# A change to a kernel

A Trainium2 kernel in raw Bass. Each change is traced through the code before it is run; then its result is given, and at the end why.

## The inputs

From the reference program:

~~~python
kernel_name = 'mk_decoder_preln_d1_seqx_r2_9cd521'
~~~

The reference program's inputs, by name, type and shape:

~~~text
x: float32 [2, 2048, 512]
ctx_1024: float32 [2, 77, 512]
mask_BxS2_ik0: int32 [2, 77]
L0_attn_Wq: float32 [1024, 512]
L0_attn_Wk: float32 [1024, 512]
L0_attn_Wv: float32 [1024, 512]
L0_attn_Wo: float32 [512, 1024]
L0_attn_rel_bias: float32 [32, 16]
L0_xattn_Wq: float32 [512, 512]
L0_xattn_bq: float32 [512]
L0_xattn_Wk: float32 [512, 512]
L0_xattn_bk: float32 [512]
L0_xattn_Wv: float32 [512, 512]
L0_xattn_bv: float32 [512]
L0_xattn_Wo: float32 [512, 512]
L0_xattn_bo: float32 [512]
L0_ffn_routing_token: float32 [512]
L0_ffn_gamma_light: float32 [512]
L0_ffn_w1_light: float32 [512, 256]
L0_ffn_b1_light: float32 [256]
L0_ffn_w2_light: float32 [256, 512]
L0_ffn_b2_light: float32 [512]
L0_ffn_gamma_heavy: float32 [512]
L0_ffn_w1_heavy: float32 [512, 2048]
L0_ffn_b1_heavy: float32 [2048]
L0_ffn_w2_heavy: float32 [2048, 512]
L0_ffn_b2_heavy: float32 [512]
~~~

## The kernel

This version passes the check below. Parts that the changes do not touch are left out, as marked.

~~~python
from contextlib import ExitStack
import concourse.bass as bass
from concourse import mybir
F32 = mybir.dt.float32
F32R = mybir.dt.float32r
I32 = mybir.dt.int32
U32 = mybir.dt.uint32
ALU = mybir.AluOpType
ACT = mybir.ActivationFunctionType
AX = mybir.AxisListType
P = 128
NB, S, D = 2, 2048, 512
H, DK = 16, 64
INNER = H * DK
KT = D // P
NT = S // P
BUCKETS, MAX_DIST = 32, 128
EPS = 1e-5
NH = NB * H
QW = 1024
QBLK = S // QW
STEPS = QBLK * NT
GROUPS = STEPS // 2
HALF_GROUPS = GROUPS // QBLK
NEAR = 3 * P
# ... lines 26 to 28 left out
BLOCKS = S // 512
LOOKBACK = 2 * P
def near_columns(step):
    qb, kt = divmod(step, NT)
    first = (kt - 1) * P
    a = max(first, qb * QW, 0)
    b = min(first + NEAR, (qb + 1) * QW)
    return (a - qb * QW, b - qb * QW, a - first) if a < b else None
def segments(step):
    qb, kt = divmod(step, NT)
    near = near_columns(step)
    if near is None:
        return [(0, QW, "after" if kt * P < qb * QW else "before")]
    a, b, _ = near
    parts = [(0, a, "before"), (b, QW, "after"), (a, b, "near")]
    return [p for p in parts if p[0] < p[1]]
NEAR_STEPS = [s for s in range(STEPS) if near_columns(s)]
N_NEAR = len(NEAR_STEPS)
PROJ_GROUPS = {4 * tb + 1 + i: (tb, i) for tb in range(BLOCKS) for i in range(3)}
# ... lines 48 to 58 stand in the diff
        return 0, NT - 1 - LAST_MAX + g
    return 1, g - FIRST_MAX
def attention(nc, io, scr):
    with ExitStack() as c:
        def sb(name, shape, dt=F32):
            return c.enter_context(nc.sbuf_tensor(name, shape, dt))
# ... lines 65 to 67 left out
        xn_lo = sb("xn_lo", [P, KT, S], F32R)
        stacks = sb("stacks", [P, 2, 4, S], F32R)
        QA, KA, QB, KX = range(4)
        first_keys = sb("first_keys", [P, 2, LOOKBACK], F32R)
# ... lines 72 to 78 stand in the diff
        near_bias = sb("near_bias", [P, 2, NEAR])
        near_s = sb("near_s", [P, 2, NEAR])
        far_bias = sb("far_bias", [P, 2, 4])
# ... lines 82 to 85 left out
        sums = sb("sums", [P, 512])
        stats = sb("stats", [P, 2, 6])
        moments = sb("moments", [P, 2, 2])
        rstd = sb("rstd", [P, 2, 2])
        expo = sb("expo", [P, 1])
        ident = sb("ident", [P, P])
# ... lines 92 to 99 stand in the diff
        x_in = c_q[:, 0:2 * D].rearrange("p (a d) -> p a d", d=D)
        xn = c_q[:, 2 * D:4 * D].rearrange("p (a d) -> p a d", d=D)
        v_out = c_k[:, :].rearrange("p (a n) -> p a n", n=INNER)
        bucket = c_d[0:BUCKETS, 0:RT]
        rtab = c_d[0:H, RT:2 * RT]
        wv_in = probs[:, :, :].rearrange("p a (b n) -> p (a b) n", n=1024)
        wv_hi = stacks[:, 1, 0:2, :].rearrange("p a (b n) -> p (a b) n", n=1024)
        wv_lo = stacks[:, 0, 0:2, :].rearrange("p a (b n) -> p (a b) n", n=1024)
        ps = c.enter_context(nc.psum_tensor("ps", [P, 8, 512], F32))
        SC, PV, PB, MX = 0, 4, 5, 6
# ... lines 110 to 117 stand in the diff
        s["xn_stored"] = tuple(sem(f"a_xn_stored_{q}") for q in range(NT // 4))
        s["xn_ready"] = tuple(sem(f"a_xn_ready_{q}") for q in range(BLOCKS))
        block = c.enter_context(nc.Block())
        x_rows = io["x"].rearrange("b (t p) d -> (b t) p d", p=P)
        scr_v = scr["v"].rearrange("b h p t e -> (b h) p t e")
        scr_ctx = scr["ctx"].rearrange("b h e s -> (b h) e s")
        def past(engine, name, value):
            if not isinstance(value, int) or value > 0:
                engine.wait_ge(name, value)
        def heads(engine, head):
# ... lines 128 to 130 left out
            with engine.Fori(0, NH // 2 - 2) as j:
                head(j * 2 + 1, j, 1)
                head(j * 2 + 2, j + 1, 0)
            for n in range(NH - 3, NH):
                head(n, n // 2, n % 2)
        def parts(n):
            inside = not isinstance(n, int)
            carry = inside or n > 0
            own = inside or n >= 0
            nxt = inside or -1 <= n < NH - 1
            prep = inside or n < NH - 2
            return carry, own, nxt, prep
        def has_max(n, g):
            _, own, nxt, _ = parts(n)
            return own if g <= LAST_MAX else nxt
        @block.gpsimd
        def _(pool):
            pool.memset(ones[:], 1.0)
            pool.memset(expo[:], -0.5)
            pool.memset(ident[:], 0.0).then_inc(s["zeros"], 1)
            for side in range(2):
                pool.memset(stacks[0:64, side, QB, :].bitcast(F32), 0.0)
                pool.memset(first_keys[0:64, side, :].bitcast(F32), 0.0).then_inc(s["zeros"], 1)
            pool.wait_ge(s["zeros"], 3)
# ... lines 155 to 163 left out
            def head(n, k, side):
                carry, own, nxt, prep = parts(n)
                if prep:
                    pool.wait_ge(s["w_hi"], n + 3)
                    pool.tensor_tensor(w_lo[:], w_in[:], w_hi[:].bitcast(F32), ALU.subtract).then_inc(s["w_split"], 1)
                if not own:
                    return
                for st in range(STEPS):
# ... lines 172 to 174 left out
                    pool.wait_ge(s["exped"], n * STEPS + st + 1)
                    pr = probs[:, st % PT_RING, :]
                    if kt == 1:
                        past(pool, s["sum_out"], 2 * n + qb - 1)
                        pool.tensor_tensor(acc[:, qb, :], probs[:, (st - 1) % PT_RING, :], pr, ALU.add).then_inc(s["summed"], 2)
                    else:
                        pool.wait_ge(s["summed"], n * STEPS + st)
                        pool.tensor_tensor(acc[:, qb, :], acc[:, qb, :], pr, ALU.add).then_inc(s["summed"], 1)
            heads(pool, head)
        @block.sync
        def _(sp):
# ... lines 186 to 190 left out
            for n in s["xn_stored"] + s["vstored"]:
                sp.sem_inc(n, 1)
            def store_rows(group):
                cols = slice(group * 512, (group + 1) * 512)
                sp.wait_ge(s["xlo"], group * 4 + 4)
                sp.dma_start(scr["xn"][0][:, :, cols], xn_hi[:, :, cols].bitcast(F32)).then_inc(s["xn_stored"][group], 16)
                sp.dma_start(scr["xn"][1][:, :, cols], xn_lo[:, :, cols].bitcast(F32)).then_inc(s["xn_stored"][group], 16)
# ... lines 198 to 208 left out
            sp.dma_start(scr["rtab"], rtab).then_inc(s["bias_stored"], 16)
            sp.dma_start(scr["rconst"], rconst[:]).then_inc(s["bias_stored"], 16)
            sp.wait_ge(s["bias_stored"], 32)
            sp.dma_start(scr["near"], bass.AP(scr["rtab_h"], P - 1, [[RT, H], [-1, P], [1, NEAR]])).then_inc(s["near_tab"], 16)
            norms(1, 0)
            sp.wait_ge(s["near_tab"], 16)
            for side in range(2):
                sp.wait_ge(s["vstored"][side], NB * 16 * NT // 2 + 1)
            for q in range(BLOCKS):
# ... lines 218 to 225 stand in the diff
                    cols = slice(tb * 512, (tb + 1) * 512)
                    sp.wait_ge(s["k_hi"], 4 * m + tb + 1)
                    sp.wait_ge(s["step_lo"], 4 * m + tb + 1)
                    sp.dma_start(stacks[:, side, KX, cols].bitcast(F32), c_k[:, cols]).then_inc(s["fill_max"], 16)
                    sp.dma_start(stacks[:, side, QA, cols].bitcast(F32), c_q[:, cols]).then_inc(s["fill_max"], 16)
                for tb in range(BLOCKS):
                    cols = slice(tb * 512, (tb + 1) * 512)
                    own = slice(LOOKBACK + tb * 512, LOOKBACK + (tb + 1) * 512)
                    for half in range(2):
# ... lines 235 to 240 stand in the diff
                    q0 = qb * QW + half * 512
                    sp.dma_start(scr_ctx[n, :, q0:q0 + 512], ctx_out[64 * half:64 * half + 64, :]).then_inc(s["ctx_stored"], 16)
            def xn_block(tb, reload):
                if reload:
                    cols = slice(tb * 512, (tb + 1) * 512)
                    sp.wait_ge(s["proj"], 4 * H - BLOCKS + tb + 1)
                    sp.dma_start(xn_hi[:, :, cols].bitcast(F32), scr["xn"][0][:, :, cols]).then_inc(s["xn_ready"][tb], 16)
                    sp.dma_start(xn_lo[:, :, cols].bitcast(F32), scr["xn"][1][:, :, cols]).then_inc(s["xn_ready"][tb], 16)
                else:
                    sp.sem_inc(s["xn_ready"][tb], 32)
            def head(n, side, h_next=None, h_weights=None, reload=False):
                carry, own, nxt, prep = parts(n)
                if nxt:
                    fill(n + 1, 1 - side)
                    past(sp, s["pved"], n * STEPS)
                    sp.dma_start(v_head[:, 1 - side, :, :], scr_v[n + 1]).then_inc(s["v_in"][1 - side], 16)
                    sp.dma_start(near_bias[:, 1 - side, :], scr["near"][h_next]).then_inc(s["near_in"][1 - side], 16)
                    sp.dma_start(far_bias[:, 1 - side, :], scr["rconst"][h_next].partition_broadcast(P)).then_inc(s["far_in"][1 - side], 16)
                if h_weights is not None:
                    sp.wait_ge(s["w_split"], n + 3)
                    sp.dma_start(w_in[:], io["wqk"][h_weights]).then_inc(s["w_in"], 16)
                    xn_block(0, reload)
                if own:
                    guard(n, side, 1)
# ... lines 265 to 276 stand in the diff
            head(-2, 0, None, 1)
            head(-1, 1, 0, 2)
            head(0, 0, 1, 3)
# ... lines 280 to 288 left out
                head(n, 0, j * 2 + 1, j * 2 + 3)
                head(n + 1, 1, j * 2 + 2, j * 2 + 4)
            head(NH - 4, 0, H - 3, H - 1)
# ... lines 292 to 297 stand in the diff
        def _(pe):
            pe.wait_ge(s["consts_in"], 48)
            pe.matmul(ps[0:H, MX, :], rb_in[:], bucket, start=True, stop=True).then_inc(s["bias_mm"], 1)
# ... lines 301 to 304 left out
            with pe.Fori(0, NB) as b:
                def turn(t):
# ... lines 307 to 310 left out
                    for k in range(KT):
                        mm = pe.transpose(ps[:, t % 2, k * P:(k + 1) * P], xn[:, t % 2, k * P:(k + 1) * P], ident[:])
# ... lines 313 to 327 left out
                for t in range(NT + 1):
                    if t < NT:
                        turn(t)
                    if t >= 1:
# ... lines 332 to 347 stand in the diff
                for a in range(PIECE * piece, PIECE * (piece + 1)):
                    kk, wi, xi = TERMS[a]
                    mm = pe.matmul(ps[:, PB, :], w[wi][:, kk, :], xs[xi][:, kk, tb * 512:(tb + 1) * 512],
                                   start=a == 0, stop=a == len(TERMS) - 1)
                if piece == 2:
                    mm.then_inc(s["proj"], 1)
            def max_half(n, side, g, pair, i):
                late, qt = max_tile(g)
                m, mside = (n + 1, 1 - side) if late else (n, side)
                if i == 0:
                    if late and g == FIRST_MAX and pair == 0:
                        pe.wait_ge(s["fill_max"], FILLS_MAX * (m + 1))
                    past(pe, s["max_done"], NT * 2 * m + 2 * qt + pair)
# ... lines 361 to 363 left out
                if i == 1:
                    mm.then_inc(s["maxed"], 1)
            def score(side, st, half, kind):
                qb, kt = divmod(st, NT)
                keys = slice(kt * P, (kt + 1) * P)
                q = slice(qb * QW + half * 512, qb * QW + half * 512 + 512)
                out = ps[:, SC + 2 * (st % 2) + half, :]
                if kind == "first":
                    return pe.matmul(out, first_keys[:, side, keys], stacks[:, side, QB, q], start=True, stop=True)
                if kind == "high":
                    return pe.matmul(out, stacks[:, side, KA, keys], stacks[:, side, QA, q], start=False, stop=True, skip_group_check=True)
                return pe.matmul(out, stacks[64:128, side, KX, keys], stacks[64:128, side, QB, q], start=False, stop=True, skip_group_check=True)
            def row_tiles(n, side, g, which, own, base):
# ... lines 377 to 381 left out
                if base and which == 1:
                    mm.then_inc(s["scored"], 1)
            def value(n, k, side, st):
# ... lines 385 to 387 left out
                if kt == 0:
                    past(pe, s["ctx_raw"], 2 * n + qb)
                for half in range(2):
                    mm = pe.matmul(ps[64 * half:64 * half + 64, PV, :], v_head[:, side, kt, :],
# ... lines 392 to 398 stand in the diff
            def head(n, k, side):
                carry, own, nxt, prep = parts(n)
                for g in range(GROUPS):
                    start = g % HALF_GROUPS == 0
                    if own:
                        past(pe, s["exped"], n * STEPS + 2 * g - 1)
                        if g == 0:
                            pe.wait_ge(s["fill_score"], FILLS_SCORE * (n + 1))
                        if start:
                            pe.wait_ge(s["neg_in"], 16 * (2 * n + g // HALF_GROUPS + 1))
                    row_tiles(n, side, g, 0, own, own and not start)
                    for which in range(2):
                        if not own:
                            continue
                        if which == 1:
                            past(pe, s["exped"], n * STEPS + 2 * g)
                        st = 2 * g + which
                        if start:
                            for half in range(2):
                                score(side, st, half, "first")
                        for half in range(2):
                            mm = score(side, st, half, "high")
                        if start or which == 0:
# ... lines 422 to 436 stand in the diff
                        value(n, k, side, 2 * g - 1)
                    elif carry and g == 0:
                        value(n - 1, None, 1 - side, STEPS - 2)
                        value(n - 1, None, 1 - side, STEPS - 1)
                    if g in SUM_GROUPS:
# ... lines 442 to 456 stand in the diff
            act.copy(rtab, ps[0:H, MX, :]).then_inc(s["bias_table"], 1)
            act.wait_ge(s["wv_in"], 16)
            act.copy(wv_hi, wv_in).then_inc(s["wv_hi"], 1)
            with act.Fori(0, NB) as b:
                def hi(t):
# ... lines 462 to 465 left out
                    act.copy(xn_hi[:, :, t * P:(t + 1) * P], ps[:, t % 2, :].rearrange("p (k n) -> p k n", k=KT)).then_inc(s["xhi"], 1)
                def vout(t):
                    g = b * NT + t
                    act.wait_ge(s["vstored"][t % 2], b * (8 * NT) + 16 * (t // 2) + 1)
                    for half in range(2):
                        act.wait_ge(s["vps"], 2 * g + half + 1)
                        act.copy(v_out[:, t % 2, half * 512:(half + 1) * 512], ps[:, 2 + (2 * t + half) % 4, :]).then_inc(s["vout"], 1)
                def store(t):
                    act.wait_ge(s["vout"], (b * NT + t) * 2 + 2)
                    act.dma_start(scr["v"][1 - b, :, :, t, :].rearrange("h p e -> p h e"),
# ... lines 476 to 480 left out
                        vout(t - 1)
                        store(t - 1)
            def split_w(m):
# ... lines 484 to 501 stand in the diff
                act.copy(sums[:], ps[:, PB, :]).then_inc(s["sum_out"], 1)
            def values_out(n, qb):
                act.wait_ge(s["pved"], n * STEPS + NT * (qb + 1))
                past(act, s["ctx_stored"], 32 * (2 * n + qb))
                act.copy(ctx_out[:], ps[:, PV, :]).then_inc(s["ctx_raw"], 1)
            def exp(n, k, side, st):
                act.wait_ge(s["scored"], n * STEPS + st + 1)
                if st == 0:
                    act.wait_ge(s["far_in"][side], k * 16 + 16)
                past(act, s["pved"], n * STEPS + st - PT_RING + 1)
                past(act, s["summed"], n * STEPS + st - PT_RING + 1)
                sc = ps[:, SC + 2 * (st % 2):SC + 2 * (st % 2) + 2, :].rearrange("p a n -> p (a n)")
                if st in NEAR_STEPS:
                    act.wait_ge(s["biased"], n * N_NEAR + NEAR_STEPS.index(st) + 1)
                for a, z, which in segments(st):
                    if which == "near":
                        ins = act.activation(probs[:, st % PT_RING, a:z], near_s[:, st % 2, 0:z - a], ACT.Exp)
                    else:
                        bias = {"before": far_bias[:, side, 1:2], "after": far_bias[:, side, 0:1]}[which]
                        ins = act.activation(probs[:, st % PT_RING, a:z], sc[:, a:z], ACT.Exp, bias=bias)
                ins.then_inc(s["exped"], 1)
# ... lines 523 to 534 stand in the diff
                            step_hi(n + 2, tb)
                        if tb == BLOCKS - 1 and nxt:
# ... lines 537 to 542 stand in the diff
                        values_out(n, 0)
                    if g in SUM_GROUPS:
                        qb = SUM_GROUPS[g]
                        if own if qb == 0 else carry:
                            sums_out(n if qb == 0 else n - 1, qb)
            heads(act, head)
            values_out(NH - 1, 1)
            sums_out(NH - 1, 1)
        @block.vector
        def _(dve):
# ... lines 553 to 557 left out
            dve.tensor_tensor(wv_lo, wv_in, wv_hi.bitcast(F32), ALU.subtract).then_inc(s["wv_lo"], 1)
            with dve.Fori(0, NB) as b:
                def stat(t):
# ... lines 561 to 564 left out
                    dve.sem_inc(s["held"], 1)
# ... lines 566 to 568 left out
                def norm(t):
# ... lines 570 to 573 left out
                    dve.tensor_scalar(xn[:, t % 2, :], x_in[:, t % 2, :], moments[:, t % 2, 0:1], rstd[:, t % 2, 1:2],
                                      ALU.subtract, ALU.mult).then_inc(s["xn"], 1)
                def lo(t):
                    g = b * NT + t
                    dve.wait_ge(s["xhi"], g + 1)
                    dve.tensor_tensor(xn_lo[:, :, t * P:(t + 1) * P], ps[:, t % 2, :].rearrange("p (k n) -> p k n", k=KT),
                                      xn_hi[:, :, t * P:(t + 1) * P].bitcast(F32), ALU.subtract).then_inc(s["xlo"], 1)
# ... lines 581 to 590 left out
            dve.memset(c_d[64:128, 0:LOOKBACK], 0.0).then_inc(s["lead"], 1)
            dve.wait_ge(s["lead"], 1)
            def largest(n, side, g, pair):
# ... lines 594 to 596 left out
                dve.wait_ge(s["maxed"], at + 1)
                dve.tensor_reduce(maxes[:, qt, pair:pair + 1], ps[:, MX:MX + 2, :], AX.XY, ALU.max).then_inc(s["max_done"], 1)
            def guards(m, k, side, half):
                q = slice(half * 8, half * 8 + 8)
                dve.wait_ge(s["max_done"], NT * 2 * m + NT * (half + 1))
                dve.tensor_reduce(max_q[:, q], maxes[:, q, :], AX.X, ALU.max).then_inc(s["neg1"], 1)
# ... lines 603 to 612 stand in the diff
                a, z, j0 = near_columns(st)
                dve.wait_ge(s["scored"], n * STEPS + st + 1)
                if st == 0:
# ... lines 616 to 679 stand in the diff
    return [x for v in s.values() for x in (v if isinstance(v, tuple) else (v,))]
TB = 4
NTILES = NB * NT
# ... lines 683 to 690 left out
def middle(nc, io, scr, out):
    with ExitStack() as c:
        def sb(name, shape, dt=F32):
            return c.enter_context(nc.sbuf_tensor("m_" + name, shape, dt))
# ... lines 695 to 713 left out
        ctx = sb("ctx", [P, 2, INNER // P, P])
# ... lines 715 to 733 left out
        ident = sb("ident", [P, P])
        ps = c.enter_context(nc.psum_tensor("m_ps", [P, 8, 512], F32))
# ... lines 736 to 766 left out
        def _(sp):
# ... lines 768 to 770 left out
            sp.dma_start(mask_i[:], io["mask"].partition_broadcast(P)).then_inc(s["weights_kv"], 16)
            sp.dma_start(bv[:], io["bv"].partition_broadcast(CL)).then_inc(s["weights_kv"], 16)
            for t in range(2):
                sp.dma_start(ctx[:, t, :, :], scr_ctx[0, t]).then_inc(s["ctx_in"][t], 16)
# ... lines 775 to 777 left out
            for dst, name in ROWS_1:
                sp.dma_start(dst[:], io[name].partition_broadcast(P)).then_inc(s["weights_1"], 16)
            for dst, name in LOADS_2:
                sp.dma_start(dst[:], io[name]).then_inc(s["weights_2"], 16)
            for dst, name in ROWS_2:
                sp.dma_start(dst[:], io[name].partition_broadcast(P)).then_inc(s["weights_2"], 16)
            def iteration(j, a, here, last=False):
                side = a % 2
                if here(0) and not last:
                    sp.wait_ge(s["ctx_lo"], j + 1)
                    sp.dma_start(ctx[:, side, :, :], scr_ctx[(j + 2) // NT, (j + 2) % NT]).then_inc(s["ctx_in"][side], 16)
                if here(2):
                    sp.wait_ge(s["r3"], j - 1)
                    sp.dma_start(scr_r3[j - 2], r3[:, side, :]).then_inc(s["r3_stored"][side], 16)
                    if a == 1:
                        sp.dma_start(scr["s"][(j - 5) // TB], sdot[:]).then_inc(s["s_stored"], 16)
# ... lines 794 to 811 left out
        def _(pool):
            pool.memset(expo[:], -0.5)
            pool.memset(k2[:], 0.0).then_inc(s["zero"], 1)
            pool.memset(ident[:], 0.0).then_inc(s["zero"], 1)
# ... lines 816 to 827 left out
            def iteration(j, a, here):
                if here(0):
                    pool.wait_ge(s["ctx_hi"], j + 1)
                    pool.tensor_tensor(ctx_lo[:, a % 2, :, :], ctx[:, a % 2, :, :], ctx_hi[:, a % 2, :, :].bitcast(F32), ALU.subtract).then_inc(s["ctx_lo"], 1)
                if a == 2 and here(2):
                    pool.wait_ge(s["v2"], NB)
                    if known(j - 2):
                        pool.wait_ge(s["o2mm"], j - 2)
                        pool.sem_inc(s["held_pool"], 1)
# ... lines 837 to 967 left out
        def _(act):
# ... lines 969 to 978 left out
            act.copy(wo_hi[:], wo[:]).then_inc(s["wo_hi"], 1)
            def iteration(j, a, here):
                if here(0):
# ... lines 982 to 984 left out
                    act.copy(ctx_hi[:, a % 2, :, :], ctx[:, a % 2, :, :]).then_inc(s["ctx_hi"], 1)
                if here(2):
                    for m in range(CM):
# ... lines 988 to 990 left out
                        act.copy(pt[:, HPT * m:HPT * (m + 1), :], ps[0:CL, TP + m % 2, :].rearrange("p (k n) -> p k n", n=P)).then_inc(s["pt"], 1)
# ... lines 992 to 995 left out
                if here(2):
# ... lines 997 to 999 left out
                    act.copy(o2[:], ps[:, PV, :].rearrange("p (m n) -> p m n", n=P)).then_inc(s["o2"], 1)
# ... lines 1001 to 1030 left out
        def _(dve):
# ... lines 1032 to 1044 left out
                dve.sem_inc(s["held"], 1)
# ... lines 1046 to 1048 left out
            def iteration(j, a, here):
# ... lines 1050 to 1077 left out
                if here(2):
# ... lines 1079 to 1103 left out
                    dve.tensor_scalar(r3[:, a % 2, :], xn3[:, a % 2, :], sq[:, 1:2], float(D) ** 0.5, ALU.mult, ALU.mult).then_inc(s["r3"], 1)
# ... lines 1105 to 1121 left out
def routed(nc, io, scr, out, index):
    with ExitStack() as c:
        def sb(name, shape, dt=F32):
            return c.enter_context(nc.sbuf_tensor("r_" + name, shape, dt))
# ... lines 1126 to 1143 left out
        rows = sb("rows", [P, S])
# ... lines 1145 to 1147 left out
        own = sb("own", [P, P])
        edge_own, edge = sb("edge_own", [P, NB]), sb("edge", [P, NB])
        over, tie, pick = (sb(n, [P, NB, NT]) for n in ("over", "tie", "pick"))
        run, place, zeros = (sb(n, [P, NB, NT]) for n in ("run", "place", "zeros"))
# ... lines 1152 to 1160 left out
        ident, ones = sb("ident", [P, P]), sb("ones", [P, P])
        ps = c.enter_context(nc.psum_tensor("r_ps", [P, 8, 512], F32))
# ... lines 1163 to 1172 left out
        def spread(ap):
            return ap.unsqueeze(2).to_broadcast([P, NB, NT])
        @block.sync
        def _(sp):
            for b in range(NB):
                sp.dma_start(s_max[:, b, 0:NT].rearrange("p (q t) -> p q t", t=TB),
                             scr["s"].rearrange("(b q) p t -> b p q t", b=NB)[b]).then_inc(s["s_in"], 16)
            for dst, name in LOADS:
                sp.dma_start(dst[:], io[name]).then_inc(s["weights"], 16)
            for dst, name in ROWS:
                sp.dma_start(dst[:], io[name].partition_broadcast(P)).then_inc(s["weights"], 16)
        @block.gpsimd
        def _(pool):
            pool.memset(ones[:], 1.0)
            pool.memset(zeros[:], 0.0)
            pool.memset(ident[:], 0.0).then_inc(s["zero"], 1)
# ... lines 1189 to 1193 left out
            for b in range(NB):
                pool.wait_ge(s["index"], b + 1)
                for t in range(HT):
                    pool.indirect_dma_start(r3[:, b, t, :], None, scr["r3"], bass.IndirectOffsetOnAxis(index[b][t][:, 0:1], 0)).then_inc(s["gathered"][b], 16)
# ... lines 1198 to 1205 left out
        def _(pe):
# ... lines 1207 to 1218 left out
            for lv in range(LEVELS):
                pe.wait_ge(s["en"], lv + 1)
                pe.matmul(ps[:, 0, 0:1], own[:], enough[:], start=True, stop=True).then_inc(s["en_mm"], 1)
# ... lines 1222 to 1269 left out
        def _(act):
# ... lines 1271 to 1280 left out
            act.copy(rows[:], ps[:, 4:8, :].rearrange("p a n -> p (a n)")).then_inc(s["bcr"], 1)
            act.wait_ge(s["weights"], N_LOADS)
            for b in range(NB):
                for t in range(HT):
                    act.wait_ge(s["tr"], HT * b + t + 1)
                    act.copy(turned[:, :, t * P:(t + 1) * P], ps[:, t % 2, :].rearrange("p (k n) -> p k n", k=KT)).then_inc(s["trt"], 1)
# ... lines 1287 to 1290 left out
        def _(dve):
# ... lines 1292 to 1301 left out
            with dve.Fori(0, N_ITERS // UNROLL) as r:
                for i in (r * UNROLL + u for u in range(UNROLL)):
                    dve.tensor_tensor(low[:], s_max[:], neg_a[:].unsqueeze(2).to_broadcast([P, NB, NT + 1]), ALU.min).then_inc(s["low"], 1)
                    dve.wait_ge(s["low"], i + 1)
                    dve.tensor_tensor(dif[:], low[:, :, 0:NT], spread(low[:, :, NT]), ALU.subtract).then_inc(s["dif"], 1)
# ... lines 1307 to 1309 left out
                    dve.scalar_tensor_tensor(neg_a[:], logs[:], ROUTE_EPS, low[:, :, NT], ALU.mult, ALU.add).then_inc(s["neg_a"], 1)
                    dve.wait_ge(s["neg_a"], i + 1)
                dve.sem_inc(s["m3"], 1)
            dve.tensor_tensor(low[:, :, 0:NT], s_max[:, :, 0:NT], spread(neg_a[:]), ALU.subtract).then_inc(s["kept"], 1)
# ... lines 1314 to 1319 left out
            dve.tensor_tensor(score[:], ex[:], kept[:], ALU.mult).then_inc(s["score"], 1)
            dve.wait_ge(s["score"], 1)
            dve.tensor_scalar(weight[:], score[:], -1.0, 1.0, ALU.mult, ALU.add).then_inc(s["w"], 1)
# ... lines 1323 to 1327 left out
            for lv in range(LEVELS):
# ... lines 1329 to 1338 left out
                dve.tensor_scalar(found[:], ps[:, 0, 0:1], 1.0, -1.0, ALU.mult, ALU.add).then_inc(s["f1"], 1)
# ... lines 1340 to 1344 left out
            for b in range(NB):
                first = slice(b * P // NB, b * P // NB + 1)
# ... lines 1347 to 1352 left out
            dve.tensor_tensor(tie[:], score[:], spread(edge[:]), ALU.is_equal).then_inc(s["over"], 1)
# ... lines 1354 to 1360 left out
            dve.tensor_tensor(place[:], run[:], tot(2), ALU.subtract).then_inc(s["r2"], 1)
# ... lines 1362 to 1364 left out
            dve.tensor_tensor(place[:], run[:], spread(need[:]), ALU.add).then_inc(s["r3s"], 1)
# ... lines 1366 to 1368 left out
            dve.tensor_tensor(place[:], run[:], tie[:], ALU.mult).then_inc(s["r3s"], 1)
# ... lines 1370 to 1377 left out
            dve.tensor_tensor(place[:], run[:], tot(4), ALU.subtract).then_inc(s["p1"], 1)
# ... lines 1379 to 1381 left out
            dve.tensor_tensor(place[:], run[:], pick[:], ALU.mult).then_inc(s["p2"], 1)
# ... lines 1383 to 1399 left out
            for k in range(KT):
                ins = dve.tensor_scalar(w1[:, k, :], w1[:, k, :], gamma[:, k:k + 1], None, ALU.mult)
            ins.then_inc(s["gam"], 1)
            for b in range(NB):
                dve.wait_ge(s["y_in"][b], 16 * HT)
                for t in range(HT):
# ... lines 1406 to 1409 left out
                    dve.scalar_tensor_tensor(y[:, b, t, :], r3[:, b, t, :], picked[:, b, t, 1:2], y[:, b, t, :], ALU.mult, ALU.add).then_inc(s["y"], 1)
# ... lines 1411 to 1413 left out
def program(nc, io, out):
    scr = {}
    index = [[nc.alloc_sbuf_tensor(f"index{b}{t}", [P, 1], I32) for t in range(HT)] for b in range(NB)]
    rt = nc.dram_tensor("scr_rtab", (H, RT), F32, kind="Internal")
    scr["rtab_h"] = rt
    scr["rtab"] = rt.ap()
    scr["rconst"] = nc.dram_tensor("scr_rconst", (H, 4), F32, kind="Internal").ap()
    scr["near"] = nc.dram_tensor("scr_near", (H, P, NEAR), F32, kind="Internal").ap()
# ... lines 1422 to 1427 stand in the diff
    clear(nc, middle(nc, io, scr, out))
    routed(nc, io, scr, out, index)
def kernel(**inputs):
# ... lines 1431 to 1481 left out
    half = BUCKETS // 2
# ... lines 1483 to 1488 left out
~~~

## The check

Each version is built for the chip and then run in the instruction-level simulator with its race detector on. The run must end, and the outputs must be finite and agree with the reference within bounds. A version can fail by a data race, a semaphore race, a deadlock, NaN or inf, wrong values, a read of memory that it has not written, or a refusal by the build. The simulator fills memory that was never written with NaN and refuses most reads of bytes that still belong to an earlier tile.

## Change 1, to the kernel above

~~~diff
--- before.py
+++ after.py
@@ -48,11 +48,10 @@
 EVAC_GROUPS = {4 * tb + 3: tb for tb in range(BLOCKS)}
 SPLIT_GROUPS = {4 * (tb + 1) % GROUPS: tb for tb in range(BLOCKS)}
 FIRST_MAX, LAST_MAX = 3, 2
-TURN_GROUPS = {12: 0, 4: 1}
 SUM_GROUPS = {12: 0, 4: 1}
-RECIP_GROUPS = {13: (0, 0), 14: (0, 2), 5: (1, 0), 6: (1, 2)}
-PIECES = 4
-PIECE_COLS = 512 // PIECES
+RECIP_GROUPS = {13: 0, 5: 1}
+CONTEXT_GROUPS = {14: 0, 6: 1}
+PART = 2 * 512 // P
 FILLS_MAX, FILLS_SCORE = 16 * 2 * BLOCKS, 16 * (3 * BLOCKS + 1)
 def max_tile(g):
     if g <= LAST_MAX:
@@ -72,7 +71,6 @@
         c_q = sb("c_q", [P, S])
         c_k = sb("c_k", [P, S])
         c_d = sb("c_d", [P, LOOKBACK + S])
-        dk = sb("dk", [64, 512])
         v_head = sb("v_head", [P, 2, NT, DK])
         probs = sb("probs", [P, PT_RING, QW])
         acc = sb("acc", [P, QBLK, QW])
@@ -92,8 +90,9 @@
         ones = sb("ones", [P, DK])
         maxes = sb("maxes", [P, NT, 2])
         max_q = sb("max_q", [P, NT])
-        neg_max = sb("neg_max", [P, NT])
-        neg_row = sb("neg_row", [NT // 2, 2, P], F32R)
+        neg_max = sb("neg_max", [P, NT], F32R)
+        part = sb("part", [P, PART])
+        part_inv = sb("part_inv", [P, PART])
         rb_in = sb("rb_in", [BUCKETS, H])
         rb_t = sb("rb_t", [H, BUCKETS])
         rconst = sb("rconst", [H, 4])
@@ -110,8 +109,9 @@
         names = """const_ready consts_in bias_table bias_mm bias_stored wv_in wv_hi wv_lo stat
             moment rstd1 rstd2 xn turned xhi xlo vps vout w_in w_hi w_split
             proj q_hi k_own k_hi q_lo step step_hi step_lo fill_max fill_score
-            maxed max_done neg1 turn_in turn_done neg_ready neg_in
-            scored biased exped summed pved summ sum_out recip ctx_raw ctx near_tab held ctx_stored zeros lead""".split()
+            maxed max_done neg1 neg_ready neg_stored neg_in
+            scored biased exped summed pved summ sum_out spread recip recip_stored recip_in
+            ctx_raw ctx near_tab held ctx_stored zeros lead""".split()
         s = {n: sem("a_" + n) for n in names}
         for n in ("x_in", "vstored", "v_in", "near_in", "far_in"):
             s[n] = (sem(f"a_{n}_0"), sem(f"a_{n}_1"))
@@ -218,8 +218,12 @@
                 sp.sem_inc(s["xn_ready"][q], 32)
             def guard(m, side, half):
                 sp.wait_ge(s["neg_ready"], 2 * m + half + 1)
+                sp.sem_inc(s["held"], 1)
+                past(sp, s["neg_in"], 16 * (2 * m + half))
+                sp.dma_start(scr["neg"][half].rearrange("(p t) -> p t", p=P), neg_max[:, half * 8:half * 8 + 8].bitcast(F32)).then_inc(s["neg_stored"], 16)
+                sp.wait_ge(s["neg_stored"], 32 * m + 16 * half + 16)
                 sp.dma_start(stacks[0:1, side, QB, half * QW:(half + 1) * QW].bitcast(F32).rearrange("o (t p) -> o t p", p=P),
-                             neg_row[:, half, :].bitcast(F32)).then_inc(s["neg_in"], 16)
+                             scr["neg"][half].rearrange("(o p t) -> o t p", o=1, p=P), allow_slow_non_contiguous=True).then_inc(s["neg_in"], 16)
             def fill(m, side):
                 past(sp, s["scored"], (m - 1) * STEPS)
                 for tb in range(BLOCKS):
@@ -235,6 +239,19 @@
                         sp.dma_start(stacks[64 * half:64 * half + 64, side, KA, cols].bitcast(F32), c_d[0:64, own]).then_inc(s["fill_score"], 16)
                     sp.dma_start(stacks[64:128, side, QB, cols].bitcast(F32), c_q[0:64, cols]).then_inc(s["fill_score"], 16)
                 sp.dma_start(first_keys[64:128, side, :].bitcast(F32), c_k[64:128, 0:LOOKBACK]).then_inc(s["fill_score"], 16)
+            def divisors(n, qb):
+                sp.wait_ge(s["sum_out"], 2 * n + qb + 1)
+                for half in range(2):
+                    rows = slice(64 * half, 64 * half + 64)
+                    sp.dma_start(part[rows, :], sums[64 * half:64 * half + 1, :].rearrange("o (p c) -> o p c", c=PART)).then_inc(s["spread"], 16)
+                sp.wait_ge(s["recip"], 2 * n + qb + 1)
+                sp.sem_inc(s["held"], 1)
+                past(sp, s["recip_in"], 64 * n + 32 * qb)
+                sp.dma_start(scr["inv"][qb].rearrange("(p c) -> p c", c=PART), part_inv[:]).then_inc(s["recip_stored"], 16)
+                sp.wait_ge(s["recip_stored"], 32 * n + 16 * qb + 16)
+                for half in range(2):
+                    sp.dma_start(sums[64 * half:64 * half + 64, :],
+                                 scr["inv"][qb, half * 512:(half + 1) * 512].partition_broadcast(64)).then_inc(s["recip_in"], 16)
             def store_ctx(n, qb):
                 sp.wait_ge(s["ctx"], 2 * n + qb + 1)
                 for half in range(2):
@@ -265,12 +282,14 @@
                 if h_weights is not None:
                     xn_block(1, reload)
                 if carry:
+                    divisors(n - 1, 1)
                     store_ctx(n - 1, 1)
                 if h_weights is not None:
                     xn_block(2, reload)
                 if nxt:
                     guard(n + 1, 1 - side, 0)
                 if own:
+                    divisors(n, 0)
                     store_ctx(n, 0)
                 if h_weights is not None:
                     xn_block(3, reload)
@@ -292,6 +311,7 @@
             head(NH - 3, 1, H - 2)
             head(NH - 2, 0, H - 1)
             head(NH - 1, 1)
+            divisors(NH - 1, 1)
             store_ctx(NH - 1, 1)
             sp.wait_ge(s["ctx_stored"], NH * QBLK * 32)
         @block.tensor
@@ -332,16 +352,11 @@
                         values(t - 1)
             def project(m, tb, piece):
                 if piece == 0:
-                    past(pe, s["k_hi"], 4 * m + tb)
-                    past(pe, s["step"], 4 * m + tb)
+                    past(pe, s["step_lo"], 4 * m + tb)
                     if tb == 1:
                         past(pe, s["sum_out"], 2 * (m - 2))
                     if tb == 3:
                         past(pe, s["sum_out"], 2 * (m - 2) + 1)
-                    if tb == 1:
-                        past(pe, s["neg_ready"], 2 * (m - 2) + 2)
-                    if tb == 3:
-                        past(pe, s["neg_ready"], 2 * (m - 1) + 1)
                     if tb == 0:
                         pe.wait_ge(s["w_split"], m + 1)
                     pe.wait_ge(s["xn_ready"][tb], (m + 1) * 32)
@@ -392,7 +407,9 @@
                                    probs[:, st % PT_RING, half * 512:(half + 1) * 512],
                                    start=kt == 0, stop=kt == NT - 1)
                 mm.then_inc(s["pved"], 1)
-            def sum_of(n, qb):
+            def sum_of(n, qb, stepped):
+                pe.wait_ge(s["step_lo"], stepped)
+                past(pe, s["sum_out"], 2 * n + qb)
                 pe.wait_ge(s["summed"], n * STEPS + NT * (qb + 1))
                 pe.matmul(ps[0:64, PB, :], ones[:], acc[:, qb, 0:512], start=True, stop=True)
                 pe.matmul(ps[64:128, PB, :], ones[:], acc[:, qb, 512:1024], start=True, stop=True).then_inc(s["summ"], 1)
@@ -422,15 +439,6 @@
                             mm.then_inc(s["scored"], 1)
                     if prep and g in PROJ_GROUPS:
                         project(n + 2, *PROJ_GROUPS[g])
-                    if g in TURN_GROUPS:
-                        half = TURN_GROUPS[g]
-                        if own if half else nxt:
-                            m = n if half else n + 1
-                            pe.wait_ge(s["turn_in"], 2 * m + half + 1)
-                            if prep:
-                                pe.wait_ge(s["k_hi"], 4 * (n + 2) + g // 4)
-                                pe.wait_ge(s["step"], 4 * (n + 2) + g // 4)
-                            pe.transpose(ps[0:NT // 2, PB, 0:P], neg_max[:, half * 8:half * 8 + 8], ident[:]).then_inc(s["turn_done"], 1)
                     row_tiles(n, side, g, 1, own, own and not start)
                     if own and g > 0:
                         value(n, k, side, 2 * g - 2)
@@ -442,15 +450,13 @@
                         qb = SUM_GROUPS[g]
                         of = n if qb == 0 else n - 1
                         if own if qb == 0 else carry:
-                            if qb == 1 or nxt:
-                                pe.wait_ge(s["neg_ready"], 2 * (n if qb else n + 1) + qb + 1)
-                            sum_of(of, qb)
+                            sum_of(of, qb, 4 * (n + 2) + g // 4 if prep else 4 * NH)
             pe.wait_ge(s["vout"], NB * 2 * NT)
             heads(pe, head)
             pe.wait_ge(s["exped"], NH * STEPS)
             for st in (STEPS - 2, STEPS - 1):
                 value(NH - 1, None, 1, st)
-            sum_of(NH - 1, 1)
+            sum_of(NH - 1, 1, 4 * NH)
         @block.scalar
         def _(act):
             act.wait_ge(s["bias_mm"], 1)
@@ -484,18 +490,19 @@
                 act.wait_ge(s["w_in"], 16 * (m + 1))
                 past(act, s["proj"], 4 * m)
                 act.copy(w_hi[:], w_in[:]).then_inc(s["w_hi"], 1)
-            def take_out(m, tb):
+            def queries_out(m, tb):
                 cols = slice(tb * 512, (tb + 1) * 512)
                 act.wait_ge(s["proj"], 4 * m + tb + 1)
                 if tb == 0:
                     past(act, s["fill_max"], FILLS_MAX * m)
                     past(act, s["fill_score"], FILLS_SCORE * m)
                 act.copy(c_q[0:64, cols].bitcast(F32R), ps[0:64, PB, :]).then_inc(s["q_hi"], 1)
+            def keys_out(m, tb):
                 act.copy(c_d[64:128, LOOKBACK + tb * 512:LOOKBACK + (tb + 1) * 512], ps[64:128, PB, :]).then_inc(s["k_own"], 1)
-                act.copy(c_k[0:64, cols].bitcast(F32R), ps[64:128, PB, :]).then_inc(s["k_hi"], 1)
+                act.copy(c_k[0:64, tb * 512:(tb + 1) * 512].bitcast(F32R), ps[64:128, PB, :]).then_inc(s["k_hi"], 1)
             def step_hi(m, tb):
                 act.wait_ge(s["step"], 4 * m + tb + 1)
-                act.copy(c_d[0:64, LOOKBACK + tb * 512:LOOKBACK + (tb + 1) * 512].bitcast(F32R), dk[:]).then_inc(s["step_hi"], 1)
+                act.copy(c_d[0:64, LOOKBACK + tb * 512:LOOKBACK + (tb + 1) * 512].bitcast(F32R), ps[0:64, PB, :]).then_inc(s["step_hi"], 1)
             def sums_out(n, qb):
                 act.wait_ge(s["summ"], 2 * n + qb + 1)
                 past(act, s["ctx"], 2 * n + qb)
@@ -523,12 +530,12 @@
             def head(n, k, side):
                 carry, own, nxt, prep = parts(n)
                 for g in range(GROUPS):
+                    if g == 0 and prep:
+                        split_w(n + 2)
                     if own:
                         exp(n, k, side, 2 * g)
-                    if g == 0 and prep:
-                        split_w(n + 2)
                     if prep and g in EVAC_GROUPS:
-                        take_out(n + 2, EVAC_GROUPS[g])
+                        queries_out(n + 2, EVAC_GROUPS[g])
                     if g in SPLIT_GROUPS:
                         tb = SPLIT_GROUPS[g]
                         if tb < BLOCKS - 1 and prep:
@@ -537,6 +544,8 @@
                             step_hi(n + 1, tb)
                     if own:
                         exp(n, k, side, 2 * g + 1)
+                    if prep and g in EVAC_GROUPS:
+                        keys_out(n + 2, EVAC_GROUPS[g])
                     if g == 0 and carry:
                         values_out(n - 1, 1)
                     if g == HALF_GROUPS and own:
@@ -603,10 +612,8 @@
                 dve.wait_ge(s["neg1"], 2 * m + half + 1)
                 if half == 0:
                     dve.wait_ge(s["far_in"][side], k * 16 + 16)
-                dve.tensor_scalar(neg_max[:, q], max_q[:, q], -1.0, far_bias[:, side, 2:3], ALU.mult, ALU.subtract).then_inc(s["turn_in"], 1)
-            def rows(m, half):
-                dve.wait_ge(s["turn_done"], 2 * m + half + 1)
-                dve.tensor_copy(neg_row[:, half, :], ps[0:NT // 2, PB, 0:P]).then_inc(s["neg_ready"], 1)
+                past(dve, s["neg_stored"], 16 * (2 * m + half - 1))
+                dve.tensor_scalar(neg_max[:, q], max_q[:, q], -1.0, far_bias[:, side, 2:3], ALU.mult, ALU.subtract).then_inc(s["neg_ready"], 1)
             def near(n, k, side, st):
                 if st not in NEAR_STEPS:
                     return
@@ -616,64 +623,62 @@
                     dve.wait_ge(s["near_in"][side], k * 16 + 16)
                 sc = ps[:, SC + 2 * (st % 2):SC + 2 * (st % 2) + 2, :].rearrange("p a n -> p (a n)")[:, a:z]
                 dve.tensor_tensor(near_s[:, st % 2, 0:z - a], sc, near_bias[:, side, j0:j0 + z - a], ALU.add).then_inc(s["biased"], 1)
-            def low_parts(m, tb):
+            def queries_low(m, tb):
                 cols = slice(tb * 512, (tb + 1) * 512)
                 dve.wait_ge(s["q_hi"], 4 * m + tb + 1)
                 dve.tensor_tensor(c_q[64:128, cols].bitcast(F32R), ps[0:64, PB, :], c_q[0:64, cols], ALU.subtract).then_inc(s["q_lo"], 1)
+            def step(m, tb):
                 dve.wait_ge(s["k_hi"], 4 * m + tb + 1)
-                past(dve, s["step_lo"], 4 * m + tb)
-                dve.tensor_tensor(dk[:], ps[64:128, PB, :], c_d[64:128, tb * 512:(tb + 1) * 512], ALU.subtract).then_inc(s["step"], 1)
+                dve.wait_ge(s["q_lo"], 4 * m + tb + 1)
+                dve.tensor_tensor(ps[0:64, PB, :], ps[64:128, PB, :], c_d[64:128, tb * 512:(tb + 1) * 512], ALU.subtract).then_inc(s["step"], 1)
             def step_lo(m, tb):
                 cols = slice(tb * 512, (tb + 1) * 512)
                 dve.wait_ge(s["step_hi"], 4 * m + tb + 1)
-                dve.tensor_tensor(c_k[64:128, cols].bitcast(F32R), dk[:], c_d[0:64, LOOKBACK + tb * 512:LOOKBACK + (tb + 1) * 512],
+                dve.tensor_tensor(c_k[64:128, cols].bitcast(F32R), ps[0:64, PB, :], c_d[0:64, LOOKBACK + tb * 512:LOOKBACK + (tb + 1) * 512],
                                   ALU.subtract).then_inc(s["step_lo"], 1)
-            def reciprocals(n, qb, first):
-                if first == 0:
-                    dve.wait_ge(s["sum_out"], 2 * n + qb + 1)
-                for piece in (first, first + 1):
-                    cols = slice(piece * PIECE_COLS, (piece + 1) * PIECE_COLS)
-                    dve.reciprocal(sums[:, cols], sums[:, cols]).then_inc(s["recip"], 1)
+            def reciprocals(n, qb):
+                dve.wait_ge(s["spread"], 64 * n + 32 * qb + 32)
+                past(dve, s["recip_stored"], 32 * n + 16 * qb)
+                dve.reciprocal(part_inv[:], part[:]).then_inc(s["recip"], 1)
             def context(n, qb):
-                dve.wait_ge(s["recip"], (n * QBLK + qb + 1) * PIECES)
+                dve.wait_ge(s["recip_in"], 64 * n + 32 * qb + 32)
                 dve.wait_ge(s["ctx_raw"], 2 * n + qb + 1)
                 dve.tensor_tensor(ctx_out[:], ctx_out[:], sums[:], ALU.mult).then_inc(s["ctx"], 1)
             def head(n, k, side):
                 carry, own, nxt, prep = parts(n)
                 for g in range(GROUPS):
+                    stepped = None
+                    if g in SPLIT_GROUPS:
+                        tb = SPLIT_GROUPS[g]
+                        if tb < BLOCKS - 1 and prep:
+                            stepped = (n + 2, tb)
+                        if tb == BLOCKS - 1 and nxt:
+                            stepped = (n + 1, tb)
                     if has_max(n, g):
                         largest(n, side, g, 0)
                     if own:
                         near(n, k, side, 2 * g)
-                    if g in TURN_GROUPS:
-                        half = TURN_GROUPS[g]
-                        if own if half else nxt:
-                            rows(n if half else n + 1, half)
-                    if prep and g in EVAC_GROUPS:
-                        low_parts(n + 2, EVAC_GROUPS[g])
+                    if stepped:
+                        step(*stepped)
                     if own:
                         near(n, k, side, 2 * g + 1)
                     if has_max(n, g):
                         largest(n, side, g, 1)
+                    if stepped:
+                        step_lo(*stepped)
+                    if prep and g in EVAC_GROUPS:
+                        queries_low(n + 2, EVAC_GROUPS[g])
                     if g == FIRST_MAX + NT // 2 - 1 and nxt:
                         guards(n + 1, k + side, 1 - side, 0)
                     if g == LAST_MAX and own:
                         guards(n, k, side, 1)
-                    if g in SPLIT_GROUPS:
-                        tb = SPLIT_GROUPS[g]
-                        if tb < BLOCKS - 1 and prep:
-                            step_lo(n + 2, tb)
-                        if tb == BLOCKS - 1 and nxt:
-                            step_lo(n + 1, tb)
-                    if g in RECIP_GROUPS:
-                        qb, first = RECIP_GROUPS[g]
-                        if own if qb == 0 else carry:
-                            reciprocals(n if qb == 0 else n - 1, qb, first)
-                            if first:
-                                context(n if qb == 0 else n - 1, qb)
+                    for groups, act_on in ((RECIP_GROUPS, reciprocals), (CONTEXT_GROUPS, context)):
+                        if g in groups:
+                            qb = groups[g]
+                            if own if qb == 0 else carry:
+                                act_on(n if qb == 0 else n - 1, qb)
             heads(dve, head)
-            for first in (0, 2):
-                reciprocals(NH - 1, 1, first)
+            reciprocals(NH - 1, 1)
             context(NH - 1, 1)
     return all_of(s)
 def all_of(s):
@@ -1422,6 +1427,8 @@
     scr["v"] = nc.dram_tensor("scr_v", (NB, H, P, NT, DK), F32, kind="Internal").ap()
     scr["xn"] = nc.dram_tensor("scr_xn", (2, P, KT, S), F32, kind="Internal").ap()
     scr["ctx"] = nc.dram_tensor("scr_ctx", (NB, H, DK, S), F32, kind="Internal").ap()
+    scr["inv"] = nc.dram_tensor("scr_inv", (QBLK, QW), F32, kind="Internal").ap()
+    scr["neg"] = nc.dram_tensor("scr_neg", (QBLK, QW), F32, kind="Internal").ap()
     clear(nc, attention(nc, io, scr))
     scr["r3"] = nc.dram_tensor("scr_r3", (NB * S, D), F32, kind="Internal").ap()
     scr["s"] = nc.dram_tensor("scr_s", (NBLK, P, TB), F32, kind="Internal").ap()
~~~

### Trace

1. The hunks, in order.
- Tables: `TURN_GROUPS`, `PIECES` removed; `RECIP_GROUPS = {13: 0, 5: 1}`, `CONTEXT_GROUPS = {14: 0, 6: 1}`, `PART` = 8.
- Buffers: `dk`, `neg_row` removed; `neg_max` becomes F32R; `part`, `part_inv` [128, 8] added.
- Semaphores: `turn_in`, `turn_done` out; `neg_stored`, `spread`, `recip_stored`, `recip_in` in.
- SP: `guard` goes through DRAM `scr["neg"]`; `divisors` is new and precedes `store_ctx`.
- PE: `project` waits on `step_lo`; the turn transposes go; `sum_of` waits on `step_lo` and `sum_out`.
- ACT: `take_out` splits into `queries_out` and `keys_out`; `step_hi` reads bank PB; `split_w` moves before `exp`.
- DVE: `step` writes PB partitions 0-63 in place of `dk`; the reciprocal runs on `part`; the group order changes.
- DRAM: `scr["inv"]`, `scr["neg"]`, each [2, 1024].

2. Does `guard` put each value in the right place? `neg_max[:, half*8:half*8+8]` is stored at flat p*8+t, and the load takes `"(o p t) -> o t p"` with o=1, p=128, so t=8. The destination index is t*128+p, the query number. F32R rounding moves from the copy into `neg_row` to the `tensor_scalar` into `neg_max`, and both DMAs bitcast. Correct.

3. Can the `guard` buffers be overwritten early? The previous store of the same columns is number 2(m-1)+half+1 = 2m+half-1, and DVE waits `16 * (2 * m + half - 1)`. For DRAM `neg[half]`, `past(sp, s["neg_in"], 16 * (2 * m + half))` drains every earlier load, and the store is waited for before the load. The Trainium skill says that a DMA reading another's output needs the first one's full completion count, and that is present. Row 0 of QB was last read by head m-2, and `fill` has waited `scored` (m-1)*STEPS earlier on SP. Closed.

4. Does bank PB stay free of overlap? Take m=n+2, tb=0. PE projects in groups 1 to 3. ACT `queries_out` reads 0:64, then `keys_out` reads 64:128. DVE `queries_low` reads 0:64 after `q_hi`; against `keys_out` that is a different quadrant, which the Trainium skill says does not collide. `step` waits `k_hi` and `q_lo` before overwriting 0:64. ACT `step_hi` waits `step`, and `step_lo` waits `step_hi`.

At g=4 `sum_of` waits `step_lo` 4(n+2)+1, exactly tb=0. Project tb=1 at g=5 waits `sum_out` 2(m-2)=2n, the count after (n-1, 1). At g=12 the wait is 4(n+2)+3 (tb=2); at g=13 it is `sum_out` 2n+1. At g=1 `step_lo` 4m is tb=3 of the head before, made in g=0. `step` has one PSUM input and an fp32 output, which is legal. Closed.

5. Is `divisors` right in data and hazards? Row 0 and row 64 of `sums`, 512 values each, become 64×8 in `part`; `inv[qb]` has flat index p*8+c, so half 0 is 0..511 and half 1 is 512..1023. Each half is broadcast over its own 64 partitions. `sums` is overwritten only after `recip`, which follows the full `spread` count 64n+32qb+32. `part_inv` is protected by `recip_stored` 32n+16qb. ACT `sums_out` waits `ctx`. No data fault.

6. Does moving `split_w` before `exp` block anything? It waits `w_in` 16(n+3), loaded by SP in head n-1 after `w_split` n+2, and `proj` 4(n+2), finished in PE head n-1 group 15. It closes.

7. Is there a cycle through SP? DVE now waits on SP inside head n: `reciprocals(n - 1, 1)` at g=5 waits `spread`, which only `divisors(n - 1, 1)` increments. On SP that follows `guard(n, side, 1)` and `xn_block(1, reload)`. `guard` needs `neg_ready` 2n+2, made by DVE at the end of g=2, so it passes. Without reload, `xn_block` is a plain `sem_inc`, so ordinary heads proceed.

8. What does `xn_block(1, True)` wait for? `sp.wait_ge(s["proj"], 4 * H - BLOCKS + tb + 1)` with H=16, BLOCKS=4, tb=1 is 62. The 62nd increment comes from m=15, tb=1, piece 2. PE projects m=n+2, so that is head 13; `PROJ_GROUPS` puts (1, 2) at g=7.

Which SP head reloads? The calls around it are left out, but the counts fix it. `project` waits `xn_ready[tb]` (m+1)*32. One 32 is given before the heads and head -2 gives the second, so head n gives that for m=n+3. The reload for m=16, the first head of the second batch, therefore belongs to n=13. A later one would leave PE without 17*32 at project m=16.

9. Can PE reach g=7 of head 13 while DVE stands in g=5? In g=5 DVE runs `largest(n, side, 5, 0)`, `near`, `largest(..., 1)`, then stops in `reciprocals(12, 1)`.

PE at g=6 works on max tile qt=6-3=3 of m=14. `max_half` waits `past(pe, s["max_done"], NT * 2 * m + 2 * qt + pair)`: 32*14+6=454 for pair 0 and 455 for pair 1. The last value DVE supplied is qt=2, pair 1, which makes 32*14+6=454. Pair 0 therefore passes. Pair 1 needs `largest(n, side, 6, 0)`, which stands after the blocked reciprocal in DVE order.

The body of `row_tiles` is left out, but both calls for g=6 precede all of g=7, and DVE expects a `maxed` for both pairs in g=6. PE therefore stops before `project(15, 1, 2)`.

10. The cycle in head 13: DVE waits `spread` for head 12, half 1; SP has not issued it because it waits `proj` 62; PE has not reached g=7 because it waits `max_done` 455; DVE owes that at g=6. Could another engine break it? `proj` comes only from PE, `max_done` only from DVE, and `spread` only from `divisors`. Could SP already have passed `xn_block(1)`? `proj` 62 needs m=15, tb=1, which PE cannot finish before g=7. Each queue here runs in program order, so no schedule escapes.

11. Was this wait harmless before? The old `reciprocals` waited only for `sum_out`, from ACT, and what stood behind `xn_block(1)` was `store_ctx(n - 1, 1)`. Its first consumer is `values_out(n, 0)` at g=8, through `ctx_stored`, after the g=7 projection. The old order therefore closes, and the new DVE wait at g=5 is what makes the loop.

12. The other reload positions: `xn_block(0)` needs `proj` 61 at g=3, and `guard` feeds g=8, so it passes. `xn_block(2)` needs 63 at g=11, before the reciprocal for half 0 at g=13, so it passes too. Only block 1 stands wrongly.

13. Weighing: data placement, PSUM hand-offs and DRAM round trips hold. The circular wait of step 10 is met on every schedule once the reload head is reached, with no earlier fault found. The forecast is that the run stops in head 13 with SP, PE and DVE waiting on one another.

Verdict before the run: it deadlocks (chance of passing: 5 in 100).

### Result

The version deadlocked.

~~~text
DeadlockException: Deadlock detected!
simulate(): machine quiescent with 27 timeline(s) still parked — deadlock:
  Core 0: PE waits for DVE, DVE waits for SP, SP waits for PE.
  The program has branches, so an instruction said to be still to come may never run.
  Core 0: PE is stuck at I-3662 (Matmult, kernel.py:377): a_max_done (Sem132) is 454 and must be >= 455. DVE I-7949 (TensorReduce, kernel.py:607) adds 1 on each pass of its loop, and DVE is stuck in that loop at I-12601; 133 more instructions would add to it.
  Core 0: DVE is stuck at I-12601 (FusedRegOps, just before kernel.py:642): a_spread (Sem144) is 800 and must be >= 832. SP I-1407 (DMACopy, kernel.py:246) would add 16, 
~~~

## Trying a fix

Step 10 finds this loop, with steps 8 and 9: PE's `a_max_done` 454 against 455 is the pair wait at g=6 of head 13. DVE's `a_spread` 800 against 832 is 64*12+32+32, owed by `divisors(12, 1)`. The cut SP line likely concerns `proj` 62.

~~~diff
--- before.py
+++ after.py
@@ -280,9 +280,9 @@
                 if own:
                     guard(n, side, 1)
-                if h_weights is not None:
-                    xn_block(1, reload)
                 if carry:
                     divisors(n - 1, 1)
                     store_ctx(n - 1, 1)
+                if h_weights is not None:
+                    xn_block(1, reload)
                 if h_weights is not None:
                     xn_block(2, reload)
~~~

SP now serves `divisors(12, 1)` after `sum_out` 26 from g=4, so DVE leaves g=5; `ctx` follows at g=6, and only then does SP wait for `proj` 62 at g=7. Block 1 of the reload is first needed in head 14 at g=5. Blocks 0, 2 and 3 already stand clear of such a loop. The remaining risk is a race or another fault in the later heads that the deadlock hid; no count changes. Chance of passing: 85 in 100.

The patched version passed the check.

The run confirms that `divisors(n - 1, 1)` and `store_ctx(n - 1, 1)` placed before `xn_block(1, reload)` break the cycle, and that no second fault stood behind it in the simulator; the patched version was not run on a chip. This cures the fault. It gives up the early issue of block 1, which now also waits for `ctx` in each head where both `carry` and `h_weights` are set. The code shows no other place to mend.

## Why change 1 failed

The rule comes from the code: each engine takes its waits in its own program order, so a DMA that DVE waits for must not stand on SP behind a wait that needs DVE's later work. Before the change, `reciprocals` waited only on ACT's `sum_out`, which made the same SP order harmless.

On a chip the same semaphore waits would never be met, so it would hang (not run).

The trace in hindsight. The forecast was right, by the true cause. Steps 8 to 10 decided it. The message names SP as waiting for PE without giving the count, so 62 rests on the code. Recounted, the counts in those steps hold, but one aside is false: step 8 says that a later reload would leave PE without 17*32, yet `xn_block` without reload also adds 32, so PE would instead project m=16 from the first batch's rows; the reload still belongs to n=13. Step 9 rested on the left-out body of `row_tiles`, and step 8 inferred the reload head from `xn_ready` counts because the calls are left out; the printed 455 and 832 fit both. The patched version, which keeps the rest of the change, settles the closings of steps 2 to 6 for the check only.

To carry over. When a compute engine's work is rerouted through a DMA queue, list every wait that stands before the new DMA on that queue, including those met only in a special head such as a reload, and check that none needs work the compute engine does after its new wait.
